# A change to a kernel

A Trainium2 kernel in raw Bass. Each change is traced through the code before it is run; then its result is given, and at the end why.

## The inputs

The reference program's inputs, by name, type and shape:

~~~text
x: float32 [128, 32, 512]
itok_B_78_3631: int32 [128]
itok_B_0_15: int32 [128]
itok_B_2_6: int32 [128]
L0_cond_log_dt: float32 [32]
L0_cond_C: float32 [32, 64, 2]
L0_cond_log_A_real: float32 [32, 64]
L0_cond_A_imag: float32 [32, 64]
L0_cond_D: float32 [32]
L1_cond_weights: float32 [16, 32, 32]
L2_cond_weights: float32 [16, 32, 32]
L3_cond_W_gate: float32 [1376, 512]
L3_cond_W_up: float32 [1376, 512]
L3_cond_W_down: float32 [512, 1376]
L3_cond_A_gate: float32 [1, 16, 16, 512]
L3_cond_B_gate: float32 [1, 16, 1376, 16]
L3_cond_A_up: float32 [1, 16, 16, 512]
L3_cond_B_up: float32 [1, 16, 1376, 16]
L3_cond_A_down: float32 [1, 16, 16, 1376]
L3_cond_B_down: float32 [1, 16, 512, 16]
~~~

## The kernel

This version passes the check below. Parts that the changes do not touch are left out, as marked.

~~~python
import math
from contextlib import ExitStack
import concourse.bass as bass
from concourse import mybir
ALU = mybir.AluOpType
ACT = mybir.ActivationFunctionType
F32 = mybir.dt.float32
F32R = mybir.dt.float32r
I32 = mybir.dt.int32
SP, ACTE = mybir.EngineType.SP, mybir.EngineType.Activation
B, C, T = 128, 32, 512
NS = 64
NCOND = 16
F = 1376
NA, RANK = 16, 16
P = 128
KT = T // P
FT = -(-F // P)
FTAIL = F - (FT - 1) * P
FP = FT * P
UI, UN = 32, T // 32
GB = P // C
NG = 2
BB = NG * GB
TB = BB * C
NBLK = B // BB
WGU = 2 * KT * FP
WCOLS = WGU + FT * T
NWC = 8
WC = WCOLS // NWC
NW0 = 2
NWP = 5
BJ = 2
BCH = [list(range(j, min(j + BJ, FT))) for j in range(0, FT, BJ)]
WA, WAD, WB, WBD = RANK * 2 * KT, RANK * FT, FT * 2 * P, T
XJ = (4, 7)
WBDJ = {1: (0, 1), 2: (2, 3), 3: (4, 5), 4: (6, 7)}
AGJ = {6: (0, 1, 2), 7: (3, 4, 5), 8: (6, 7)}
AGSJ = 9
BDJ = 5
CHJ = {2 * c - 1: c for c in range(2, len(BCH))}
MIXJ = (6, 9)
RESJ = 1
ROUND = 12582912.0
PIC = 3.1415925
C1 = 6.28125
C2 = 2.0 * math.pi - C1
K_ID, K_BLK = 0, 128
K_N = 384
K_T, K_PU, K_PV, K_S = 0, 512, 528, 560
K_PN = 568
UCOLS, VCOLS = C * UN, C * UI
X_SB = UCOLS
X_SBH = UCOLS + C
X_COS = UCOLS + 2 * C
X_CB = X_COS + UCOLS
X_V = X_CB + C
X_N = X_V + VCOLS
def cond_resid_kernel(nc, xT, x, lens, idx, ssm, dskip, cst, cstp, w1t, w2, wall, ta, tad, tb, tbd, out):
    kpad = nc.dram_tensor("kpad", (C, P + T), F32, kind="Internal").ap()
    x1p = nc.dram_tensor("x1p", (B * C, T), F32, kind="Internal").ap()
    tm_d = nc.dram_tensor("tm_d", (NCOND, C, 2, C), F32, kind="Internal").ap()
    x1p_bct = x1p.rearrange("(b c) t -> b c t", c=C)
    ctx = ExitStack()
    with ctx:
        def sem(name):
            return ctx.enter_context(nc.semaphore(name))
        def sbin(stack):
            return lambda name, shape, dt=F32: stack.enter_context(nc.sbuf_tensor(name, shape, dt))
        ps = ctx.enter_context(nc.psum_tensor("ps", [P, 8, 512], F32))
# ... lines 71 to 73 left out
        la = ps[:, 6, :]
# ... lines 75 to 77 left out
        wmp = ps[0:C, 5, :]
        def split_buffers(name, shape):
            hi = sbin(ctx)(name + "_hi", shape, F32R)
            with ExitStack() as raw_only:
                raw = sbin(raw_only)(name + "_raw", shape)
            return hi, raw, sbin(ctx)(name + "_lo", shape, F32R)
        sb = sbin(ctx)
        cs = sb("cs", [P, K_N])
# ... lines 86 to 88 left out
        w_hi, w_raw, w_lo = split_buffers("w", [P, WCOLS])
# ... lines 90 to 96 left out
        xs = sb("xs", [P, X_N])
        kk = sb("kk", [P, X_N])
        ex = sb("ex", [P, UCOLS + VCOLS])
        sm = sb("sm", [P, 24, C])
        zer = sb("zer", [C, P])
        kf = sb("kf", [UN, C, UI])
        wms = sb("wms", [C, NCOND, 2, C])
        w1s = sb("w1s", [C, NCOND, C])
        w2s = sb("w2s", [C, NCOND, C])
        prep.close()
        sb = sbin(conv)
        us = [sb("us_hi", [P, 4, KT * B], F32R), sb("us_lo", [P, 4, KT * B], F32R)]
# ... lines 109 to 111 left out
        ur = sb("ur", [P, 4, KT * B])
# ... lines 113 to 118 left out
        x1s = [sb("x1_hi", [P, T], F32R), sb("x1_lo", [P, T], F32R)]
        x3n = sb("x3n", [P, NG, T])
        xres = sb("xres", [P, NG, T])
        x3s = [sb("x3_hi", [P, KT, TB], F32R), sb("x3_lo", [P, KT, TB], F32R)]
        tsb = sb("tsb", [P, 2, TB])
        th = [sb("t_hi", [P, 2, TB], F32R), sb("t_lo", [P, 2, TB], F32R)]
# ... lines 125 to 129 left out
        io = sb("io", [P, 2, T])
        wbd = sb("wbd", [P, NG, 2, P], F32R)
        names = """pk cst small lens w12 zer kf kst kout wm wms tst u0 u1 tt0 tt1
            a1 dch ph ex tg kuv kps uhi thi usp0 usp1 usp2 usp3 tsp0 tsp1 tsp2 tsp3 whi wlo y0 y1 y2 y3
            ev0 ev1 ev2 ev3 yst0 yst1 done ag aghi aglo adg adhi adlo b0 b1 bhi blo bdg bdhi bdlo wbd
            xin xsum x1hi x1lo x3mm x3n x3t res x3hi x3lo la tm th tl gu silu mul ahi alo down
            tdone tdm tdth tdtl accd evac ost wz""".split() + [f"wl{n}" for n in range(NWC)]
        s = {n: sem("s_" + n) for n in names}
        def at(eng, value):
            return value if isinstance(value, int) else eng.snap(value)
# ... lines 140 to 144 left out
        def load_toeplitz(eng, h, p):
            src = kpad[bass.ds(h, 2), 0:T] if not isinstance(h, int) else kpad[h:h + 2, 0:T]
            src = bass.AP(src.tensor, src.offset, [[1, P], [P + T, 2], [1, T]])
            eng.dma_start(tr[:, 2 * p:2 * p + 2, :], src).then_inc(s[f"tt{p}"], 16)
        def rows_of(b):
            return b // GB, (b % GB) * C, (b % GB + 1) * C
        def entries(engine, i, which, count):
            row = ixs[0:1, bass.ds((i * 2 + which) * BB, BB)]
            _, values = nc.values_load_multi_w_load_instructions(row, engines=(engine,), min_val=0, max_val=count - 1)
            return [bass.ds(v, 1) for v in values]
        def load_ag(eng, e, batches):
            for b in batches:
                eng.dma_start(ag_raw[:, b * WA:(b + 1) * WA], ta[e[b]].rearrange("a p w -> (a p) w")
                              ).then_inc(s["ag"], 16)
        def load_wbd(eng, e, batches):
            for b in batches:
                g, p0, p1 = rows_of(b)
                eng.dma_start(wbd[p0:p1, g, :, p0:p1].bitcast(F32), tm_d[e[b]].rearrange("a c l d -> (a c) l d")
                              ).then_inc(s["wbd"], 16)
        def w_cols(n):
            return slice(n * WC, (n + 1) * WC)
        block = ctx.enter_context(nc.Block())
        @block.sync
        def _(sp):
# ... lines 169 to 184 left out
            sp.wait_ge(s["wms"], 2)
            sp.dma_start(tm_d.rearrange("s c l d -> c s l d"), wms[:]).then_inc(s["tst"], 16)
            first_mixes = entries(SP, 0, 1, NCOND)
            sp.wait_ge(s["wz"], 1)
            sp.wait_ge(s["tst"], 16)
            load_wbd(sp, first_mixes, range(BB))
            def conv_io(it, last):
                nxt = [at(sp, it * 4 + 4 + 2 * p) for p in range(2)]
                here = [at(sp, it * 4 + 2 * p) for p in range(2)]
                for p in range(2):
                    if not last:
                        sp.wait_ge(s[f"usp{2 * p}"], it + 1)
                        sp.wait_ge(s[f"usp{2 * p + 1}"], it + 1)
                        sp.dma_start(ur[:, 2 * p:2 * p + 2, :],
                                     xT[bass.ds(nxt[p], 2)].rearrange("c p w -> p c w")).then_inc(s[f"u{p}"], 16)
                        sp.wait_ge(s[f"tsp{2 * p}"], it + 1)
                        sp.wait_ge(s[f"tsp{2 * p + 1}"], it + 1)
                        load_toeplitz(sp, nxt[p], p)
                    sp.wait_ge(s[f"ev{2 * p}"], it + 1)
                    sp.wait_ge(s[f"ev{2 * p + 1}"], it + 1)
                    sp.dma_start(x1p_bct[:, bass.ds(here[p], 2), :], yo[:, 2 * p:2 * p + 2, :]
                                 ).then_inc(s[f"yst{p}"], 16)
            with sp.Fori(0, C // 4 - 1) as it:
                conv_io(it, False)
            conv_io(C // 4 - 1, True)
            sp.wait_ge(s["yst0"], 16 * C // 4)
            sp.wait_ge(s["yst1"], 16 * C // 4)
            sp.dma_start(io[:, 0, :], x1p[0:P, :]).then_inc(s["xin"], 16)
            sp.wait_ge(s["done"], 3)
            def load_adg(e, free):
                if free is not None:
                    sp.wait_ge(*free)
                for b in range(BB):
                    sp.dma_start(adg_raw[:, b * WAD:(b + 1) * WAD], tad[e[b]].rearrange("a p w -> (a p) w")
                                 ).then_inc(s["adg"], 16)
            def load_b(e, c, free):
                if free is not None:
                    sp.wait_ge(*free)
                o, w = BCH[c][0] * 2 * P, len(BCH[c]) * 2 * P
                for b in range(BB):
                    sp.dma_start(bg_raw[b * RANK:(b + 1) * RANK, c % 2, 0:w],
                                 tb[e[b], :, o:o + w].rearrange("a k w -> (a k) w")).then_inc(s[f"b{c % 2}"], 16)
            def load_bdg(e, free):
                if free is not None:
                    sp.wait_ge(*free)
                for b in range(BB):
                    sp.dma_start(bdg_raw[b * RANK:(b + 1) * RANK, :], tbd[e[b]].rearrange("a k w -> (a k) w")).then_inc(s["bdg"], 16)
            def load_x(i, g, stored=None):
                first = at(sp, i * TB + g * P)
                if stored is not None:
                    sp.wait_ge(s["ost"], stored)
                if g > 0:
                    sp.wait_ge(s["x1lo"], i * NG + g)
                sp.dma_start(io[:, 0, :], x1p[bass.ds(first, P), :]).then_inc(s["xin"], 16)
                sp.dma_start(io[:, 1, :], x[bass.ds(first, P), :]).then_inc(s["xin"], 16)
            def store_out(i):
                first = [at(sp, i * TB + g * P) for g in range(NG)]
                for g in range(NG):
                    sp.wait_ge(s["evac"], (i + 1) * NG + g + 1)
                    sp.dma_start(out[bass.ds(first[g], P), :], io[:, g, :]).then_inc(s["ost"], 16)
            def block_io(i, first, last):
                e = entries(SP, i, 0, NA)
                if first:
                    load_x(0, 1)
                load_b(e, 0, None if first else (s["gu"], (i - 1) * FT + BCH[-2][-1] + 1))
                load_b(e, 1, None if first else (s["gu"], i * FT))
                load_adg(e, None if first else (s["tdone"], i))
                load_bdg(e, None if first else (s["accd"], i))
                if not first:
                    store_out(i - 1)
                for c in range(2, len(BCH)):
                    load_b(e, c, (s["gu"], i * FT + BCH[c - 2][-1] + 1))
                    if c < 4 and not last:
                        load_x(i + 1, c - 2, i * 16 * NG if c == 2 and not first else None)
# ... lines 259 to 265 left out
        def _(pool):
            nc.gpsimd.memset(zer[:], 0.0).then_inc(s["zer"], 1)
            nc.gpsimd.memset(wbd[:].bitcast(F32), 0.0).then_inc(s["wz"], 1)
            for n in range(NWP):
                pool.wait_ge(s["whi"], n + 1)
                nc.gpsimd.tensor_tensor(w_lo[:, w_cols(n)], w_raw[:, w_cols(n)],
                                        w_hi[:, w_cols(n)].bitcast(F32), ALU.subtract).then_inc(s["wlo"], 1)
            def lows(it):
                for k in range(4):
                    pool.wait_ge(s["thi"], it * 4 + k + 1)
                    nc.gpsimd.tensor_tensor(ts_[1][:, k, :], tr[:, k, :], ts_[0][:, k, :].bitcast(F32),
                                            ALU.subtract).then_inc(s[f"tsp{k}"], 1)
            with pool.Fori(0, C // 4) as it:
                lows(it)
            for k in range(4):
                pool.wait_ge(s[f"tsp{k}"], C // 4)
            pool.wait_ge(s["yst0"], 16 * C // 4)
            pool.wait_ge(s["yst1"], 16 * C // 4)
            pool.sem_inc(s["done"], 1)
            pool.wait_ge(s["done"], 3)
            def block_sum(i, g):
                pool.wait_ge(s["xin"], (i * NG + g + 1) * 32)
                nc.gpsimd.tensor_tensor(io[:, 0, :], io[:, 0, :], io[:, 1, :], ALU.add).then_inc(s["xsum"], 1)
                pool.wait_ge(s["x1hi"], i * NG + g + 1)
                nc.gpsimd.tensor_tensor(x1s[1][:], io[:, 0, :], x1s[0][:].bitcast(F32),
                                        ALU.subtract).then_inc(s["x1lo"], 1)
            def ag_low(i):
                pool.wait_ge(s["aghi"], i + 1)
                nc.gpsimd.tensor_tensor(ag_lo[:], ag_raw[:], ag_hi[:].bitcast(F32), ALU.subtract
                                        ).then_inc(s["aglo"], 1)
            def bdg_low(i):
                pool.wait_ge(s["bdhi"], i + 1)
                nc.gpsimd.tensor_tensor(bdg_lo[:], bdg_raw[:], bdg_hi[:].bitcast(F32), ALU.subtract
                                        ).then_inc(s["bdlo"], 1)
            block_sum(0, 0)
            block_sum(0, 1)
            ag_low(0)
            def lows3(i, last):
                for j in range(FT):
                    m = P if j < FT - 1 else FTAIL
                    pool.wait_ge(s["ahi"], i * FT + j + 1)
                    nc.gpsimd.tensor_tensor(ac[1][0:m, j % 2, :], sg[0:m, j % 2, :], ac[0][0:m, j % 2, :].bitcast(F32),
                                            ALU.subtract).then_inc(s["alo"], 1)
                    if j in XJ and not last:
                        block_sum(i + 1, XJ.index(j))
                    if j == BDJ:
                        bdg_low(i)
                    if j == AGSJ and not last:
                        ag_low(i + 1)
            with pool.Fori(0, NBLK - 1) as i:
                lows3(i, False)
            lows3(NBLK - 1, True)
        @block.scalar
        def _(act):
            def w_high(chunks):
                for n in chunks:
                    act.wait_ge(s[f"wl{n}"], 16)
                    nc.scalar.activation(w_hi[:, w_cols(n)], w_raw[:, w_cols(n)], ACT.Copy).then_inc(s["whi"], 1)
# ... lines 324 to 340 left out
            act.dma_start(kpad[:, 0:P - 1], zer[:, 0:P - 1]).then_inc(s["kout"], 16)
            act.wait_ge(s["kf"], 1)
            act.dma_start(kpad[:, P - 1:P - 1 + T].rearrange("h (i j) -> i h j", j=UI), kf[:]).then_inc(s["kout"], 16)
            act.wait_ge(s["kout"], 32)
            for p in range(2):
                load_toeplitz(act, 2 * p, p)
            def highs(it, first):
                for k in range(4):
                    act.wait_ge(s[f"u{k // 2}"], it * 16 + 16)
                    if not first:
                        act.wait_ge(s[f"y{k}"], it)
                    nc.scalar.activation(us[0][:, k, :], ur[:, k, :], ACT.Copy).then_inc(s["uhi"], 1)
                    act.wait_ge(s[f"tt{k // 2}"], it * 16 + 16)
                    nc.scalar.activation(ts_[0][:, k, :], tr[:, k, :], ACT.Copy).then_inc(s["thi"], 1)
            act.wait_ge(s["tst"], 16)
            highs(0, True)
            with act.Fori(1, C // 4) as it:
                highs(it, False)
            for k in range(4):
                act.wait_ge(s[f"y{k}"], C // 4)
            act.sem_inc(s["done"], 1)
            act.wait_ge(s["done"], 3)
            def x1_hi(i, g, first=False):
                act.wait_ge(s["xsum"], i * NG + g + 1)
                if not first:
                    act.wait_ge(s["x3mm"], i * NG + g)
                nc.scalar.activation(x1s[0][:], io[:, 0, :], ACT.Copy).then_inc(s["x1hi"], 1)
            def x3_copy(i, g, first=False):
                act.wait_ge(s["x3mm"], i * NG + g + 1)
                if not first:
                    act.wait_ge(s["res"], i)
                nc.scalar.activation(x3n[:, g, :], x3p[g], ACT.Copy).then_inc(s["x3n"], 1)
            def residual(i):
                act.wait_ge(s["evac"], (i + 1) * NG)
                nc.scalar.activation(xres[:], x3n[:], ACT.Copy).then_inc(s["res"], 1)
            def ag_hi_(i):
                act.wait_ge(s["ag"], (i + 1) * 16 * BB)
                nc.scalar.activation(ag_hi[:], ag_raw[:], ACT.Copy).then_inc(s["aghi"], 1)
            def adg_hi_(i):
                act.wait_ge(s["adg"], (i + 1) * 16 * BB)
                nc.scalar.activation(adg_hi[:], adg_raw[:], ACT.Copy).then_inc(s["adhi"], 1)
            def bdg_hi_(i):
                act.wait_ge(s["bdg"], (i + 1) * 16 * BB)
                nc.scalar.activation(bdg_hi[:], bdg_raw[:], ACT.Copy).then_inc(s["bdhi"], 1)
            def b_hi(i, c):
                w = len(BCH[c]) * 2 * P
                act.wait_ge(s[f"b{c % 2}"], (i * (len(BCH) // 2) + c // 2 + 1) * 16 * BB)
                nc.scalar.activation(bg_hi[:, c % 2, 0:w], bg_raw[:, c % 2, 0:w], ACT.Copy).then_inc(s["bhi"], 1)
            def x3_hi(i):
                for g in range(NG):
                    act.wait_ge(s["x3t"], i * NG + g + 1)
                    nc.scalar.activation(x3s[0][:, :, g * P:(g + 1) * P],
                                         x3p[g].rearrange("p (k n) -> p k n", k=KT), ACT.Copy).then_inc(s["x3hi"], 1)
            def t_hi(i):
                act.wait_ge(s["tm"], i + 1)
                nc.scalar.activation(th[0][:], tsb[:], ACT.Copy).then_inc(s["th"], 1)
            def act_tile(i, j):
                m = P if j < FT - 1 else FTAIL
                act.wait_ge(s["gu"], i * FT + j + 1)
                nc.scalar.activation(sg[0:m, j % 2, :], wk[j % 2][0:m, 0:TB], ACT.Silu).then_inc(s["silu"], 1)
                act.wait_ge(s["mul"], i * FT + j + 1)
                nc.scalar.activation(ac[0][0:m, j % 2, :], sg[0:m, j % 2, :], ACT.Copy).then_inc(s["ahi"], 1)
            x1_hi(0, 0, True)
            x3_copy(0, 0, True)
            x1_hi(0, 1)
            x3_copy(0, 1, True)
            ag_hi_(0)
            b_hi(0, 0)
# ... lines 409 to 453 left out
        def _(dve):
            chain = [0]
            def link(ins):
                chain[0] += 1
                ins.then_inc(s["dch"], 1)
                dve.wait_ge(s["dch"], chain[0])
            V = nc.vector
            dve.wait_ge(s["a1"], 2)
            dve.wait_ge(s["cst"], 32)
            def v(n):
                return sm[:, n, :]
            DT, EA, A_, BI, TH = 0, 1, 2, 3, 4
# ... lines 466 to 470 left out
            def outer(dst, col, powers, n):
                return V.tensor_tensor(dst.rearrange("p (h n) -> p h n", n=n),
                                       v(col).unsqueeze(2).to_broadcast([P, C, n]),
                                       powers.unsqueeze(1).to_broadcast([P, C, n]), ALU.mult)
# ... lines 475 to 492 left out
            for lo, hi, _, top, bottom in parts:
                last = V.tensor_scalar(xs[:, lo:hi], xs[:, lo:hi], top, bottom, ALU.min, ALU.max)
            last.then_inc(s["ph"], 1)
            dve.wait_ge(s["lens"], 16)
            link(V.tensor_copy(lenf[:], leni[:]))
            link(V.tensor_scalar(mk[:], tvals, lenf[:, 0:1], None, ALU.is_lt))
            dve.wait_ge(s["w12"], 32)
            idc = cs[0:C, K_ID:K_ID + C].unsqueeze(1).to_broadcast([C, NCOND, C])
            V.tensor_tensor(w1s[:], w1s[:], idc, ALU.add)
            V.tensor_tensor(w2s[:], w2s[:], idc, ALU.add).then_inc(s["kst"], 1)
            dve.wait_ge(s["a1"], 4)
            OM, RC, EM, A2, I2, ER, EI, GR, GI, TR_, TI = 5, 6, 7, 8, 9, 10, 11, 12, 13, 14, 15
            T1, T2, PP, QQ = 16, 17, 18, 19
            link(V.tensor_scalar(v(OM), v(TH), -1.0, 1.0, ALU.mult, ALU.add))
            link(V.reciprocal(v(RC), v(OM)))
            link(V.scalar_tensor_tensor(out=v(EM), in0=v(TH), scalar=2.0, in1=v(RC), op0=ALU.mult, op1=ALU.mult))
            link(V.tensor_tensor(v(A2), v(EA), v(EA), ALU.mult))
            link(V.tensor_tensor(v(T1), aim, aim, ALU.mult))
            link(V.tensor_tensor(v(A2), v(A2), v(T1), ALU.add))
            link(V.reciprocal(v(I2), v(A2)))
            dve.wait_ge(s["tg"], 1)
            sb_, cb, sbh = xs[:, X_SB:X_SB + C], xs[:, X_CB:X_CB + C], xs[:, X_SBH:X_SBH + C]
            link(V.tensor_tensor(v(T1), sbh, sbh, ALU.mult))
            link(V.tensor_tensor(v(ER), v(EM), cb, ALU.mult))
            link(V.scalar_tensor_tensor(out=v(ER), in0=v(T1), scalar=-2.0, in1=v(ER), op0=ALU.mult, op1=ALU.add))
            link(V.scalar_tensor_tensor(out=v(EI), in0=v(EM), scalar=1.0, in1=sb_, op0=ALU.add, op1=ALU.mult))
            link(V.tensor_tensor(v(T1), v(EI), aim, ALU.mult))
            link(V.tensor_tensor(v(T2), v(ER), v(EA), ALU.mult))
            link(V.tensor_tensor(v(T1), v(T1), v(T2), ALU.subtract))
            link(V.tensor_tensor(v(GR), v(T1), v(I2), ALU.mult))
            link(V.tensor_tensor(v(T1), v(EI), v(EA), ALU.mult))
            link(V.tensor_tensor(v(T2), v(ER), aim, ALU.mult))
            link(V.tensor_tensor(v(T1), v(T1), v(T2), ALU.add))
            link(V.scalar_tensor_tensor(out=v(GI), in0=v(T1), scalar=-1.0, in1=v(I2), op0=ALU.mult, op1=ALU.mult))
            link(V.tensor_tensor(v(T1), cr, v(GR), ALU.mult))
            link(V.tensor_tensor(v(T2), ci, v(GI), ALU.mult))
            link(V.tensor_tensor(v(TR_), v(T1), v(T2), ALU.subtract))
            link(V.tensor_tensor(v(T1), cr, v(GI), ALU.mult))
            link(V.tensor_tensor(v(T2), ci, v(GR), ALU.mult))
            link(V.tensor_tensor(v(TI), v(T1), v(T2), ALU.add))
            sre, sim = csp[:, K_S:K_S + 1], csp[:, K_S + 1:K_S + 2]
            link(V.tensor_scalar(v(T1), v(TI), sim, None, ALU.mult))
            link(V.scalar_tensor_tensor(out=v(PP), in0=v(TR_), scalar=sre, in1=v(T1), op0=ALU.mult, op1=ALU.subtract))
            link(V.tensor_scalar(v(T2), v(TR_), sim, None, ALU.mult))
            link(V.scalar_tensor_tensor(out=v(QQ), in0=v(TI), scalar=sre, in1=v(T2), op0=ALU.mult, op1=ALU.add))
            us3, uc3 = kk[:, 0:UCOLS].rearrange("p (h n) -> p h n", n=UN), kk[:, UCOLS:2 * UCOLS].rearrange("p (h n) -> p h n", n=UN)
            V.tensor_tensor(us3, xs[:, 0:UCOLS].rearrange("p (h n) -> p h n", n=UN),
                            v(QQ).unsqueeze(2).to_broadcast([P, C, UN]), ALU.mult)
            link(V.tensor_tensor(uc3, xs[:, X_COS:X_COS + UCOLS].rearrange("p (h n) -> p h n", n=UN),
                                 v(PP).unsqueeze(2).to_broadcast([P, C, UN]), ALU.mult))
            link(V.tensor_tensor(kk[:, 0:UCOLS], kk[:, UCOLS:2 * UCOLS], kk[:, 0:UCOLS], ALU.subtract))
            V.tensor_tensor(kk[:, 0:UCOLS], kk[:, 0:UCOLS], ex[:, 0:UCOLS], ALU.mult)
            V.tensor_tensor(xs[:, X_V:X_N], xs[:, X_V:X_N], ex[:, UCOLS:], ALU.mult).then_inc(s["kuv"], 1)
            dve.wait_ge(s["wms"], 1)
            V.tensor_tensor(wms[:, :, 1, :].bitcast(F32R), wmp.rearrange("c (s d) -> c s d", d=C),
                            wms[:, :, 0, :], ALU.subtract).then_inc(s["wms"], 1)
            dve.wait_ge(s["kps"], 1)
            for n in range(2):
                last = V.tensor_scalar(kf[:].rearrange("i h j -> i (h j)")[:, n * 512:(n + 1) * 512], kp[n], 2.0,
                                       None, ALU.mult)
            link(last)
            dve.wait_ge(s["small"], 32)
            d0 = kf[0:1, :, 0:1].rearrange("i h j -> i (h j)")
            V.tensor_tensor(d0, d0, dsk[:], ALU.add).then_inc(s["kf"], 1)
            def w_low(chunks):
                for n in chunks:
                    dve.wait_ge(s["whi"], n + 1)
                    V.tensor_tensor(w_lo[:, w_cols(n)], w_raw[:, w_cols(n)],
                                    w_hi[:, w_cols(n)].bitcast(F32), ALU.subtract).then_inc(s["wlo"], 1)
            def evac(it, first):
                def u_low(k):
                    dve.wait_ge(s["uhi"], it * 4 + k + 1)
                    V.tensor_tensor(us[1][:, k, :], ur[:, k, :], us[0][:, k, :].bitcast(F32),
                                    ALU.subtract).then_inc(s[f"usp{k}"], 1)
                def out_of_psum(k):
                    dve.wait_ge(s[f"y{k}"], it + 1)
                    if not first:
                        dve.wait_ge(s[f"yst{k // 2}"], it * 16)
                    V.tensor_tensor(yo[:, k, :], yp[k], mk[:], ALU.mult).then_inc(s[f"ev{k}"], 1)
                u_low(0)
                u_low(1)
                u_low(2)
                out_of_psum(0)
                u_low(3)
                out_of_psum(1)
                if first:
                    w_low(range(NWP, NWC))
                out_of_psum(2)
                out_of_psum(3)
            evac(0, True)
# ... lines 583 to 590 left out
            def x3_lo(i):
                for g in range(NG):
                    dve.wait_ge(s["x3hi"], i * NG + g + 1)
                    V.tensor_tensor(x3s[1][:, :, g * P:(g + 1) * P], x3p[g].rearrange("p (k n) -> p k n", k=KT),
                                    x3s[0][:, :, g * P:(g + 1) * P].bitcast(F32), ALU.subtract
                                    ).then_inc(s["x3lo"], 1)
            def t_mask(i):
                dve.wait_ge(s["la"], i + 1)
                V.tensor_tensor(tsb[:], la.rearrange("p (u n) -> p u n", u=2),
                                blk.unsqueeze(1).to_broadcast([P, 2, TB]), ALU.mult).then_inc(s["tm"], 1)
            def t_low(i):
                dve.wait_ge(s["th"], i + 1)
                V.tensor_tensor(th[1][:], tsb[:], th[0][:].bitcast(F32), ALU.subtract).then_inc(s["tl"], 1)
            def b_low(i, c):
                w = len(BCH[c]) * 2 * P
                dve.wait_ge(s["bhi"], i * len(BCH) + c + 1)
                V.tensor_tensor(bg_lo[:, c % 2, 0:w], bg_raw[:, c % 2, 0:w],
                                bg_hi[:, c % 2, 0:w].bitcast(F32), ALU.subtract).then_inc(s["blo"], 1)
            def adg_low(i):
                dve.wait_ge(s["adhi"], i + 1)
                V.tensor_tensor(adg_lo[:], adg_raw[:], adg_hi[:].bitcast(F32), ALU.subtract
                                ).then_inc(s["adlo"], 1)
            def act_mul(i, j):
                m = P if j < FT - 1 else FTAIL
                dve.wait_ge(s["silu"], i * FT + j + 1)
                V.tensor_tensor(sg[0:m, j % 2, :], sg[0:m, j % 2, :], wk[j % 2][0:m, TB:2 * TB], ALU.mult
                                ).then_inc(s["mul"], 1)
            b_low(0, 0)
            x3_lo(0)
            t_mask(0)
            t_low(0)
# ... lines 622 to 651 left out
        @block.tensor
        def _(pe):
            mm = nc.tensor.matmul
            pe.wait_ge(s["kst"], 1)
            for c in range(NCOND):
                last = mm(wmp[:, c * C:(c + 1) * C], w1s[:, c, :], w2s[:, c, :], start=True, stop=True)
            last.then_inc(s["wm"], 1)
            pe.wait_ge(s["kuv"], 1)
            for h in range(C):
                n, o = h // (C // 2), h % (C // 2) * UI
                last = mm(kp[n][:, o:o + UI], kk[:, h * UN:(h + 1) * UN],
                          xs[:, X_V + h * UI:X_V + (h + 1) * UI], start=True, stop=True)
            last.then_inc(s["kps"], 1)
            PASSES = ((0, 0), (0, 1), (1, 0))
            def conv_block(it, first):
                for k in range(4):
                    pe.wait_ge(s[f"usp{k}"], it + 1)
                    pe.wait_ge(s[f"tsp{k}"], it + 1)
                    if not first:
                        pe.wait_ge(s[f"ev{k}"], it)
                    for c in range(KT):
                        for a, b in PASSES:
                            last = mm(yp[k][:, c * P:T], us[a][:, k, c * P:(c + 1) * P], ts_[b][:, k, 0:T - c * P],
                                      start=(c == 0 and a + b == 0), stop=(c == KT - 1 and a == 1))
                    last.then_inc(s[f"y{k}"], 1)
            conv_block(0, True)
            with pe.Fori(1, C // 4) as it:
                conv_block(it, False)
            pe.wait_ge(s["wlo"], NWC)
            def mix(i, g):
                pe.wait_ge(s["x1lo"], i * NG + g + 1)
                pe.wait_ge(s["wbd"], (i + 1) * 16 * BB)
                for n, (a, b) in enumerate(PASSES):
                    last = mm(x3p[g], wbd[:, g, a, :], x1s[b][:], start=(n == 0), stop=(n == 2))
                last.then_inc(s["x3mm"], 1)
            def transposes(i, g):
                pe.wait_ge(s["x3n"], i * NG + g + 1)
                for k in range(KT):
                    last = nc.tensor.transpose(x3p[g][:, k * P:(k + 1) * P], x3n[:, g, k * P:(k + 1) * P], ident)
                last.then_inc(s["x3t"], 1)
            def lora_a(i):
                for u in range(2):
                    for k in range(KT):
                        for a, b in PASSES:
                            w = (ag_hi[:], ag_lo[:])[a].rearrange("p (n w) -> p n w", w=2 * KT)[:, :, u * KT + k]
                            last = mm(la[:, u * TB:(u + 1) * TB], w, x3s[b][:, k, :],
                                      start=(u == 0 and k == 0 and a + b == 0), stop=(k == KT - 1 and a == 1),
                                      skip_group_check=True)
                last.then_inc(s["la"], 1)
            def gate_up(i, j):
                m = P if j < FT - 1 else FTAIL
                c = j // BJ
                out_ = [wk[j % 2][0:m, u * TB:(u + 1) * TB] for u in range(2)]
                for u in range(2):
                    for k in range(KT):
                        for a, b in PASSES:
                            mm(out_[u], wgu[a][:, u, k, j * P:j * P + m], x3s[b][:, k, :],
                               start=(u == 0 and k == 0 and a + b == 0), stop=False, skip_group_check=True)
                if j == 0:
                    pe.wait_ge(s["tl"], i + 1)
                if j % BJ == 0:
                    pe.wait_ge(s["blo"], i * len(BCH) + c + 1)
                for u in range(2):
                    for a, b in PASSES:
                        o = (j % BJ * 2 + u) * P
                        rows = (bg_hi[:, c % 2, o:o + m], bg_lo[:, c % 2, o:o + m])[a]
                        last = mm(out_[u], rows, th[b][:, u, :],
                                  start=False, stop=(u == 1 and a == 1), skip_group_check=True)
                last.then_inc(s["gu"], 1)
# ... lines 721 to 725 left out
                def project(a, b):
                    for g in range(NG):
                        mm(acc[g], act_[a][:, g * P:(g + 1) * P], wdn[b][0:m, j, :],
                           start=(j == 0 and a + b == 0), stop=False, skip_group_check=True)
# ... lines 730 to 739 left out
            def lora_b_down(i):
                for g in range(NG):
                    for a, b in PASSES:
                        rows = (bdg_hi[:], bdg_lo[:])[b]
                        last = mm(acc[g], tdt[a][:, g * P:(g + 1) * P], rows, start=False, stop=(a == 1),
                                  skip_group_check=True)
                last.then_inc(s["accd"], 1)
            for g in range(NG):
                mix(0, g)
                transposes(0, g)
            pe.wait_ge(s["x3lo"], NG)
            pe.wait_ge(s["aglo"], 1)
            lora_a(0)
            gate_up(0, 0)
            def pe_block(i, last):
                for j in range(1, FT):
                    if j >= 2:
                        pe.wait_ge(s["mul"], i * FT + j - 1)
                    gate_up(i, j)
                    if j == 1:
                        pe.wait_ge(s["evac"], (i + 1) * NG)
                    if j - 1 in MIXJ and not last:
                        transposes(i + 1, MIXJ.index(j - 1))
                    pe.wait_ge(s["ahi"], i * FT + j)
                    down(i, j - 1)
                    if j in MIXJ and not last:
                        mix(i + 1, MIXJ.index(j))
                pe.wait_ge(s["ahi"], i * FT + FT)
                down(i, FT - 1)
                if not last:
                    pe.wait_ge(s["x3lo"], i * NG + 2 * NG)
                    pe.wait_ge(s["aglo"], i + 2)
                    lora_a(i + 1)
                if not last:
                    pe.wait_ge(s["mul"], i * FT + FT)
                    gate_up(i + 1, 0)
                pe.wait_ge(s["tdtl"], i + 1)
                pe.wait_ge(s["bdlo"], i + 1)
                lora_b_down(i)
# ... lines 779 to 781 left out
def kernel(**inputs):
# ... lines 783 to 788 left out
    xT = x.transpose(1, 2, 0).reshape(C, KT, P, B)[:, :, ::-1].transpose(0, 2, 1, 3).reshape(C, P, KT * B)
    def twice(a):
        return np.concatenate([a.T, a.T], axis=0)
    ssm = np.stack([twice(g["L0_cond_log_A_real"]), twice(g["L0_cond_A_imag"]), twice(g["L0_cond_C"][..., 0]),
                    twice(g["L0_cond_C"][..., 1]), np.broadcast_to(g["L0_cond_log_dt"], (P, C))], axis=1)
    cst = np.zeros((P, K_N), np.float32)
# ... lines 795 to 807 left out
    def hidden(w):
        o = np.zeros((P, KT, FP), np.float32)
        o[:, :, :F] = w.T.reshape(KT, P, F).transpose(1, 0, 2)
        return o.reshape(P, KT * FP)
# ... lines 812 to 834 left out
    for name, a in arrays.items():
        a = np.ascontiguousarray(a)
        feeds["in_" + name] = a
        args.append(nc.dram_tensor("in_" + name, a.shape, mb.dt.from_np(a.dtype), kind="ExternalInput").ap())
    args.append(nc.dram_tensor("out_x", (B * C, T), mb.dt.from_np(np.dtype("float32")), kind="ExternalOutput").ap())
# ... lines 840 to 843 left out
~~~

## The check

Each version is built for the chip and then run in the instruction-level simulator with its race detector on. The run must end, and the outputs must be finite and agree with the reference within bounds. A version can fail by a data race, a semaphore race, a deadlock, NaN or inf, wrong values, a read of memory that it has not written, or a refusal by the build. The simulator fills memory that was never written with NaN and refuses most reads of bytes that still belong to an earlier tile.

## Change 1, to the kernel above

~~~diff
--- before.py
+++ after.py
@@ -29,7 +29,7 @@
 NWC = 8
 WC = WCOLS // NWC
 NW0 = 2
-NWP = 5
+NWP = 4
 BJ = 2
 BCH = [list(range(j, min(j + BJ, FT))) for j in range(0, FT, BJ)]
 WA, WAD, WB, WBD = RANK * 2 * KT, RANK * FT, FT * 2 * P, T
@@ -130,7 +130,7 @@
         io = sb("io", [P, 2, T])
         wbd = sb("wbd", [P, NG, 2, P], F32R)
         names = """pk cst small lens w12 zer kf kst kout wm wms tst u0 u1 tt0 tt1
-            a1 dch ph ex tg kuv kps uhi thi usp0 usp1 usp2 usp3 tsp0 tsp1 tsp2 tsp3 whi wlo y0 y1 y2 y3
+            a1 dch ph ex tg kuv kps uhi thi usp0 usp1 usp2 usp3 tsp0 tsp1 tsp2 tsp3 whi wlo wlv y0 y1 y2 y3
             ev0 ev1 ev2 ev3 yst0 yst1 done ag aghi aglo adg adhi adlo b0 b1 bhi blo bdg bdhi bdlo wbd
             xin xsum x1hi x1lo x3mm x3n x3t res x3hi x3lo la tm th tl gu silu mul ahi alo down
             tdone tdm tdth tdtl accd evac ost wz""".split() + [f"wl{n}" for n in range(NWC)]
@@ -188,15 +188,21 @@
             sp.wait_ge(s["wz"], 1)
             sp.wait_ge(s["tst"], 16)
             load_wbd(sp, first_mixes, range(BB))
-            def conv_io(it, last):
+            def conv_io(it, first, last):
                 nxt = [at(sp, it * 4 + 4 + 2 * p) for p in range(2)]
                 here = [at(sp, it * 4 + 2 * p) for p in range(2)]
+                def load_u(p):
+                    sp.wait_ge(s[f"usp{2 * p}"], it + 1)
+                    sp.wait_ge(s[f"usp{2 * p + 1}"], it + 1)
+                    sp.dma_start(ur[:, 2 * p:2 * p + 2, :],
+                                 xT[bass.ds(nxt[p], 2)].rearrange("c p w -> p c w")).then_inc(s[f"u{p}"], 16)
+                if first:
+                    load_u(0)
+                    load_u(1)
                 for p in range(2):
                     if not last:
-                        sp.wait_ge(s[f"usp{2 * p}"], it + 1)
-                        sp.wait_ge(s[f"usp{2 * p + 1}"], it + 1)
-                        sp.dma_start(ur[:, 2 * p:2 * p + 2, :],
-                                     xT[bass.ds(nxt[p], 2)].rearrange("c p w -> p c w")).then_inc(s[f"u{p}"], 16)
+                        if not first:
+                            load_u(p)
                         sp.wait_ge(s[f"tsp{2 * p}"], it + 1)
                         sp.wait_ge(s[f"tsp{2 * p + 1}"], it + 1)
                         load_toeplitz(sp, nxt[p], p)
@@ -204,9 +210,10 @@
                     sp.wait_ge(s[f"ev{2 * p + 1}"], it + 1)
                     sp.dma_start(x1p_bct[:, bass.ds(here[p], 2), :], yo[:, 2 * p:2 * p + 2, :]
                                  ).then_inc(s[f"yst{p}"], 16)
-            with sp.Fori(0, C // 4 - 1) as it:
-                conv_io(it, False)
-            conv_io(C // 4 - 1, True)
+            conv_io(0, True, False)
+            with sp.Fori(1, C // 4 - 1) as it:
+                conv_io(it, False, False)
+            conv_io(C // 4 - 1, False, True)
             sp.wait_ge(s["yst0"], 16 * C // 4)
             sp.wait_ge(s["yst1"], 16 * C // 4)
             sp.dma_start(io[:, 0, :], x1p[0:P, :]).then_inc(s["xin"], 16)
@@ -245,7 +252,8 @@
             def block_io(i, first, last):
                 e = entries(SP, i, 0, NA)
                 if first:
-                    load_x(0, 1)
+                    sp.dma_start(xres[:, 0, :], x1p[P:2 * P, :]).then_inc(s["xin"], 16)
+                    sp.dma_start(xres[:, 1, :], x[P:2 * P, :]).then_inc(s["xin"], 16)
                 load_b(e, 0, None if first else (s["gu"], (i - 1) * FT + BCH[-2][-1] + 1))
                 load_b(e, 1, None if first else (s["gu"], i * FT))
                 load_adg(e, None if first else (s["tdone"], i))
@@ -266,10 +274,20 @@
         def _(pool):
             nc.gpsimd.memset(zer[:], 0.0).then_inc(s["zer"], 1)
             nc.gpsimd.memset(wbd[:].bitcast(F32), 0.0).then_inc(s["wz"], 1)
-            for n in range(NWP):
+            pool.wait_ge(s["w12"], 32)
+            pool.wait_ge(s["cst"], 32)
+            idc = cs[0:C, K_ID:K_ID + C].unsqueeze(1).to_broadcast([C, NCOND, C])
+            nc.gpsimd.tensor_tensor(w1s[:], w1s[:], idc, ALU.add).then_inc(s["kst"], 1)
+            nc.gpsimd.tensor_tensor(w2s[:], w2s[:], idc, ALU.add).then_inc(s["kst"], 1)
+            def w_low(n):
                 pool.wait_ge(s["whi"], n + 1)
-                nc.gpsimd.tensor_tensor(w_lo[:, w_cols(n)], w_raw[:, w_cols(n)],
-                                        w_hi[:, w_cols(n)].bitcast(F32), ALU.subtract).then_inc(s["wlo"], 1)
+                nc.gpsimd.tensor_tensor(w_lo[:, w_cols(n)], w_raw[:, w_cols(n)], w_hi[:, w_cols(n)].bitcast(F32),
+                                        ALU.subtract).then_inc(s["wlo"], 1)
+            w_low(0)
+            pool.wait_ge(s["tg"], 1)
+            nc.gpsimd.tensor_tensor(xs[:, X_V:X_N], xs[:, X_V:X_N], ex[:, UCOLS:], ALU.mult).then_inc(s["kuv"], 1)
+            for n in range(1, NWP):
+                w_low(n)
             def lows(it):
                 for k in range(4):
                     pool.wait_ge(s["thi"], it * 4 + k + 1)
@@ -297,9 +315,9 @@
                 pool.wait_ge(s["bdhi"], i + 1)
                 nc.gpsimd.tensor_tensor(bdg_lo[:], bdg_raw[:], bdg_hi[:].bitcast(F32), ALU.subtract
                                         ).then_inc(s["bdlo"], 1)
-            block_sum(0, 0)
-            block_sum(0, 1)
             ag_low(0)
+            for n in range(NWP + 2, NWC):
+                w_low(n)
             def lows3(i, last):
                 for j in range(FT):
                     m = P if j < FT - 1 else FTAIL
@@ -341,18 +359,21 @@
             act.dma_start(kpad[:, 0:P - 1], zer[:, 0:P - 1]).then_inc(s["kout"], 16)
             act.wait_ge(s["kf"], 1)
             act.dma_start(kpad[:, P - 1:P - 1 + T].rearrange("h (i j) -> i h j", j=UI), kf[:]).then_inc(s["kout"], 16)
+            for k in range(4):
+                act.wait_ge(s[f"u{k // 2}"], 16)
+                nc.scalar.activation(us[0][:, k, :], ur[:, k, :], ACT.Copy).then_inc(s["uhi"], 1)
             act.wait_ge(s["kout"], 32)
+            act.wait_ge(s["tst"], 16)
             for p in range(2):
                 load_toeplitz(act, 2 * p, p)
             def highs(it, first):
                 for k in range(4):
-                    act.wait_ge(s[f"u{k // 2}"], it * 16 + 16)
                     if not first:
+                        act.wait_ge(s[f"u{k // 2}"], it * 16 + 16)
                         act.wait_ge(s[f"y{k}"], it)
-                    nc.scalar.activation(us[0][:, k, :], ur[:, k, :], ACT.Copy).then_inc(s["uhi"], 1)
+                        nc.scalar.activation(us[0][:, k, :], ur[:, k, :], ACT.Copy).then_inc(s["uhi"], 1)
                     act.wait_ge(s[f"tt{k // 2}"], it * 16 + 16)
                     nc.scalar.activation(ts_[0][:, k, :], tr[:, k, :], ACT.Copy).then_inc(s["thi"], 1)
-            act.wait_ge(s["tst"], 16)
             highs(0, True)
             with act.Fori(1, C // 4) as it:
                 highs(it, False)
@@ -360,11 +381,11 @@
                 act.wait_ge(s[f"y{k}"], C // 4)
             act.sem_inc(s["done"], 1)
             act.wait_ge(s["done"], 3)
-            def x1_hi(i, g, first=False):
+            def x1_hi(i, g, first=False, xin=io):
                 act.wait_ge(s["xsum"], i * NG + g + 1)
                 if not first:
                     act.wait_ge(s["x3mm"], i * NG + g)
-                nc.scalar.activation(x1s[0][:], io[:, 0, :], ACT.Copy).then_inc(s["x1hi"], 1)
+                nc.scalar.activation(x1s[0][:], xin[:, 0, :], ACT.Copy).then_inc(s["x1hi"], 1)
             def x3_copy(i, g, first=False):
                 act.wait_ge(s["x3mm"], i * NG + g + 1)
                 if not first:
@@ -402,7 +423,7 @@
                 nc.scalar.activation(ac[0][0:m, j % 2, :], sg[0:m, j % 2, :], ACT.Copy).then_inc(s["ahi"], 1)
             x1_hi(0, 0, True)
             x3_copy(0, 0, True)
-            x1_hi(0, 1)
+            x1_hi(0, 1, xin=xres)
             x3_copy(0, 1, True)
             ag_hi_(0)
             b_hi(0, 0)
@@ -458,6 +479,10 @@
                 ins.then_inc(s["dch"], 1)
                 dve.wait_ge(s["dch"], chain[0])
             V = nc.vector
+            def w_low(n):
+                dve.wait_ge(s["whi"], n + 1)
+                V.tensor_tensor(w_lo[:, w_cols(n)], w_raw[:, w_cols(n)], w_hi[:, w_cols(n)].bitcast(F32),
+                                ALU.subtract).then_inc(s["wlv"], 1)
             dve.wait_ge(s["a1"], 2)
             dve.wait_ge(s["cst"], 32)
             def v(n):
@@ -496,69 +521,58 @@
             dve.wait_ge(s["lens"], 16)
             link(V.tensor_copy(lenf[:], leni[:]))
             link(V.tensor_scalar(mk[:], tvals, lenf[:, 0:1], None, ALU.is_lt))
-            dve.wait_ge(s["w12"], 32)
-            idc = cs[0:C, K_ID:K_ID + C].unsqueeze(1).to_broadcast([C, NCOND, C])
-            V.tensor_tensor(w1s[:], w1s[:], idc, ALU.add)
-            V.tensor_tensor(w2s[:], w2s[:], idc, ALU.add).then_inc(s["kst"], 1)
             dve.wait_ge(s["a1"], 4)
             OM, RC, EM, A2, I2, ER, EI, GR, GI, TR_, TI = 5, 6, 7, 8, 9, 10, 11, 12, 13, 14, 15
-            T1, T2, PP, QQ = 16, 17, 18, 19
+            T1, T2, PP, QQ, XA, XB = 16, 17, 18, 19, 20, 22
+            pair = lambda n: sm[:, n:n + 2, :]
+            twice = lambda a: a.unsqueeze(1).to_broadcast([P, 2, C])
+            V.tensor_tensor(v(A2), v(EA), v(EA), ALU.mult)
+            V.tensor_tensor(v(T1), aim, aim, ALU.mult)
             link(V.tensor_scalar(v(OM), v(TH), -1.0, 1.0, ALU.mult, ALU.add))
+            V.tensor_tensor(v(A2), v(A2), v(T1), ALU.add)
             link(V.reciprocal(v(RC), v(OM)))
+            V.reciprocal(v(I2), v(A2))
             link(V.scalar_tensor_tensor(out=v(EM), in0=v(TH), scalar=2.0, in1=v(RC), op0=ALU.mult, op1=ALU.mult))
-            link(V.tensor_tensor(v(A2), v(EA), v(EA), ALU.mult))
-            link(V.tensor_tensor(v(T1), aim, aim, ALU.mult))
-            link(V.tensor_tensor(v(A2), v(A2), v(T1), ALU.add))
-            link(V.reciprocal(v(I2), v(A2)))
             dve.wait_ge(s["tg"], 1)
             sb_, cb, sbh = xs[:, X_SB:X_SB + C], xs[:, X_CB:X_CB + C], xs[:, X_SBH:X_SBH + C]
-            link(V.tensor_tensor(v(T1), sbh, sbh, ALU.mult))
+            V.tensor_tensor(v(T1), sbh, sbh, ALU.mult)
+            V.scalar_tensor_tensor(out=v(EI), in0=v(EM), scalar=1.0, in1=sb_, op0=ALU.add, op1=ALU.mult)
             link(V.tensor_tensor(v(ER), v(EM), cb, ALU.mult))
             link(V.scalar_tensor_tensor(out=v(ER), in0=v(T1), scalar=-2.0, in1=v(ER), op0=ALU.mult, op1=ALU.add))
-            link(V.scalar_tensor_tensor(out=v(EI), in0=v(EM), scalar=1.0, in1=sb_, op0=ALU.add, op1=ALU.mult))
-            link(V.tensor_tensor(v(T1), v(EI), aim, ALU.mult))
-            link(V.tensor_tensor(v(T2), v(ER), v(EA), ALU.mult))
-            link(V.tensor_tensor(v(T1), v(T1), v(T2), ALU.subtract))
-            link(V.tensor_tensor(v(GR), v(T1), v(I2), ALU.mult))
-            link(V.tensor_tensor(v(T1), v(EI), v(EA), ALU.mult))
-            link(V.tensor_tensor(v(T2), v(ER), aim, ALU.mult))
-            link(V.tensor_tensor(v(T1), v(T1), v(T2), ALU.add))
-            link(V.scalar_tensor_tensor(out=v(GI), in0=v(T1), scalar=-1.0, in1=v(I2), op0=ALU.mult, op1=ALU.mult))
-            link(V.tensor_tensor(v(T1), cr, v(GR), ALU.mult))
-            link(V.tensor_tensor(v(T2), ci, v(GI), ALU.mult))
-            link(V.tensor_tensor(v(TR_), v(T1), v(T2), ALU.subtract))
-            link(V.tensor_tensor(v(T1), cr, v(GI), ALU.mult))
-            link(V.tensor_tensor(v(T2), ci, v(GR), ALU.mult))
-            link(V.tensor_tensor(v(TI), v(T1), v(T2), ALU.add))
+            V.tensor_tensor(pair(XA), pair(ER), twice(aim), ALU.mult)
+            link(V.tensor_tensor(pair(XB), pair(ER), twice(v(EA)), ALU.mult))
+            V.tensor_tensor(v(GR), v(XA + 1), v(XB), ALU.subtract)
+            link(V.scalar_tensor_tensor(out=v(GI), in0=v(XB + 1), scalar=-1.0, in1=v(XA), op0=ALU.mult, op1=ALU.subtract))
+            link(V.tensor_tensor(pair(GR), pair(GR), twice(v(I2)), ALU.mult))
+            V.tensor_tensor(pair(XA), pair(GR), twice(cr), ALU.mult)
+            link(V.tensor_tensor(pair(XB), pair(GR), twice(ci), ALU.mult))
+            V.tensor_tensor(v(TR_), v(XA), v(XB + 1), ALU.subtract)
+            link(V.tensor_tensor(v(TI), v(XA + 1), v(XB), ALU.add))
             sre, sim = csp[:, K_S:K_S + 1], csp[:, K_S + 1:K_S + 2]
-            link(V.tensor_scalar(v(T1), v(TI), sim, None, ALU.mult))
-            link(V.scalar_tensor_tensor(out=v(PP), in0=v(TR_), scalar=sre, in1=v(T1), op0=ALU.mult, op1=ALU.subtract))
+            V.tensor_scalar(v(T1), v(TI), sim, None, ALU.mult)
             link(V.tensor_scalar(v(T2), v(TR_), sim, None, ALU.mult))
+            V.scalar_tensor_tensor(out=v(PP), in0=v(TR_), scalar=sre, in1=v(T1), op0=ALU.mult, op1=ALU.subtract)
             link(V.scalar_tensor_tensor(out=v(QQ), in0=v(TI), scalar=sre, in1=v(T2), op0=ALU.mult, op1=ALU.add))
+            dve.wait_ge(s["wms"], 1)
+            V.tensor_tensor(wms[:, :, 1, :].bitcast(F32R), wmp.rearrange("c (s d) -> c s d", d=C),
+                            wms[:, :, 0, :], ALU.subtract).then_inc(s["wms"], 1)
             us3, uc3 = kk[:, 0:UCOLS].rearrange("p (h n) -> p h n", n=UN), kk[:, UCOLS:2 * UCOLS].rearrange("p (h n) -> p h n", n=UN)
             V.tensor_tensor(us3, xs[:, 0:UCOLS].rearrange("p (h n) -> p h n", n=UN),
                             v(QQ).unsqueeze(2).to_broadcast([P, C, UN]), ALU.mult)
             link(V.tensor_tensor(uc3, xs[:, X_COS:X_COS + UCOLS].rearrange("p (h n) -> p h n", n=UN),
                                  v(PP).unsqueeze(2).to_broadcast([P, C, UN]), ALU.mult))
             link(V.tensor_tensor(kk[:, 0:UCOLS], kk[:, UCOLS:2 * UCOLS], kk[:, 0:UCOLS], ALU.subtract))
-            V.tensor_tensor(kk[:, 0:UCOLS], kk[:, 0:UCOLS], ex[:, 0:UCOLS], ALU.mult)
-            V.tensor_tensor(xs[:, X_V:X_N], xs[:, X_V:X_N], ex[:, UCOLS:], ALU.mult).then_inc(s["kuv"], 1)
-            dve.wait_ge(s["wms"], 1)
-            V.tensor_tensor(wms[:, :, 1, :].bitcast(F32R), wmp.rearrange("c (s d) -> c s d", d=C),
-                            wms[:, :, 0, :], ALU.subtract).then_inc(s["wms"], 1)
-            dve.wait_ge(s["kps"], 1)
+            V.tensor_tensor(kk[:, 0:UCOLS], kk[:, 0:UCOLS], ex[:, 0:UCOLS], ALU.mult).then_inc(s["kuv"], 1)
+            w_low(NWP)
             for n in range(2):
+                dve.wait_ge(s["kps"], n + 1)
                 last = V.tensor_scalar(kf[:].rearrange("i h j -> i (h j)")[:, n * 512:(n + 1) * 512], kp[n], 2.0,
                                        None, ALU.mult)
             link(last)
             dve.wait_ge(s["small"], 32)
             d0 = kf[0:1, :, 0:1].rearrange("i h j -> i (h j)")
             V.tensor_tensor(d0, d0, dsk[:], ALU.add).then_inc(s["kf"], 1)
-            def w_low(chunks):
-                for n in chunks:
-                    dve.wait_ge(s["whi"], n + 1)
-                    V.tensor_tensor(w_lo[:, w_cols(n)], w_raw[:, w_cols(n)],
-                                    w_hi[:, w_cols(n)].bitcast(F32), ALU.subtract).then_inc(s["wlo"], 1)
+            w_low(NWP + 1)
             def evac(it, first):
                 def u_low(k):
                     dve.wait_ge(s["uhi"], it * 4 + k + 1)
@@ -569,14 +583,17 @@
                     if not first:
                         dve.wait_ge(s[f"yst{k // 2}"], it * 16)
                     V.tensor_tensor(yo[:, k, :], yp[k], mk[:], ALU.mult).then_inc(s[f"ev{k}"], 1)
-                u_low(0)
-                u_low(1)
-                u_low(2)
-                out_of_psum(0)
-                u_low(3)
+                if first:
+                    for k in range(4):
+                        u_low(k)
+                    out_of_psum(0)
+                else:
+                    u_low(0)
+                    u_low(1)
+                    u_low(2)
+                    out_of_psum(0)
+                    u_low(3)
                 out_of_psum(1)
-                if first:
-                    w_low(range(NWP, NWC))
                 out_of_psum(2)
                 out_of_psum(3)
             evac(0, True)
@@ -615,6 +632,11 @@
                 dve.wait_ge(s["silu"], i * FT + j + 1)
                 V.tensor_tensor(sg[0:m, j % 2, :], sg[0:m, j % 2, :], wk[j % 2][0:m, TB:2 * TB], ALU.mult
                                 ).then_inc(s["mul"], 1)
+            for g, xin in enumerate((io, xres)):
+                dve.wait_ge(s["xin"], (g + 1) * 32)
+                V.tensor_tensor(xin[:, 0, :], xin[:, 0, :], xin[:, 1, :], ALU.add).then_inc(s["xsum"], 1)
+                dve.wait_ge(s["x1hi"], g + 1)
+                V.tensor_tensor(x1s[1][:], xin[:, 0, :], x1s[0][:].bitcast(F32), ALU.subtract).then_inc(s["x1lo"], 1)
             b_low(0, 0)
             x3_lo(0)
             t_mask(0)
@@ -652,16 +674,17 @@
         @block.tensor
         def _(pe):
             mm = nc.tensor.matmul
-            pe.wait_ge(s["kst"], 1)
+            pe.wait_ge(s["kst"], 2)
             for c in range(NCOND):
                 last = mm(wmp[:, c * C:(c + 1) * C], w1s[:, c, :], w2s[:, c, :], start=True, stop=True)
             last.then_inc(s["wm"], 1)
-            pe.wait_ge(s["kuv"], 1)
+            pe.wait_ge(s["kuv"], 2)
             for h in range(C):
                 n, o = h // (C // 2), h % (C // 2) * UI
                 last = mm(kp[n][:, o:o + UI], kk[:, h * UN:(h + 1) * UN],
                           xs[:, X_V + h * UI:X_V + (h + 1) * UI], start=True, stop=True)
-            last.then_inc(s["kps"], 1)
+                if (h + 1) % (C // 2) == 0:
+                    last.then_inc(s["kps"], 1)
             PASSES = ((0, 0), (0, 1), (1, 0))
             def conv_block(it, first):
                 for k in range(4):
@@ -677,7 +700,6 @@
             conv_block(0, True)
             with pe.Fori(1, C // 4) as it:
                 conv_block(it, False)
-            pe.wait_ge(s["wlo"], NWC)
             def mix(i, g):
                 pe.wait_ge(s["x1lo"], i * NG + g + 1)
                 pe.wait_ge(s["wbd"], (i + 1) * 16 * BB)
@@ -750,7 +772,10 @@
             pe.wait_ge(s["x3lo"], NG)
             pe.wait_ge(s["aglo"], 1)
             lora_a(0)
+            pe.wait_ge(s["wlo"], NWP)
+            pe.wait_ge(s["wlv"], 2)
             gate_up(0, 0)
+            pe.wait_ge(s["wlo"], NWC - 2)
             def pe_block(i, last):
                 for j in range(1, FT):
                     if j >= 2:
~~~

### Trace

1. Hunks in order.
 - `NWP` goes 5 to 4, and semaphore `wlv` is added.
 - SP `conv_io` gains `first`. Trip 0 is peeled and issues both `ur` loads up front (`u0`, `u1`, `usp*`).
 - SP `block_io(first)`: `load_x(0, 1)` becomes two DMAs into `xres` on `xin`.
 - Pool now does the `w1s`/`w2s` adds (`kst` twice), `w_low(0)`, the `xs[X_V:X_N]` product (`kuv`), then `w_low(1..3)`. After `done` it does `w_low(6)` and `w_low(7)`. Both `block_sum(0, g)` go.
 - Act copies `us[0]` for trip 0 before the `kout` wait, the `tst` wait precedes `load_toeplitz`, and `x1_hi(0, 1)` reads `xres`.
 - DVE: `sm` arithmetic is paired (slots 20 to 23), many `link`s are dropped, the `wms` step is earlier, `w_low(4)` and `w_low(5)` signal `wlv`, and block 0's `xsum`/`x1lo` move here.
 - PE waits `kst` 2, `kuv` 2, splits `kps` into two increments, and waits `wlo` 4, `wlv` 2, then `wlo` 6.

2. Weight lows. Pool increments `wlo` for chunks 0,1,2,3,6,7, six in all, which is `NWC - 2`. DVE increments `wlv` for 4 and 5. WCOLS = 11264 + 5632 = 16896 and WC = 2112. `gate_up(0, 0)` reaches column 7*1408 + 128 = 9984, inside chunk 4 (8448 to 10560). `wlo` >= 4 comes from one engine's first four signalled instructions. All gate/up columns end at 11264, inside chunk 5, and chunks 6 and 7 hold only down weights, covered by `wlo` >= 6.

3. Could `w_low(4)` on DVE, before `kf`, deadlock with Act? Act waits `kf` at the printed line after the zero-pad DMA. The old `evac(0, True)` needed `whi` = 8 before the conv could end, and the printed Act lines from there to `done` hold no `w_high` call. So all eight `whi` come in the omitted part before the `kf` wait. No cycle shows in printed lines.

4. `kst` and `kuv`. `kst` >= 2 needs both Pool adds. `kuv` gets one increment from Pool and one from DVE, and PE waits for 2, the total, so neither alone can meet it. Pool's product waits `tg` and touches only columns 1120 to 2143, while DVE reads below 1120. The writer of `ex` is omitted.

5. DVE arithmetic with fewer links. Is any result read before a signalled instruction behind it was awaited? `A2`, `T1` precede `link(OM)` and are read after it. `A2` sum precedes `link(RC)`, then `I2` reads it. `EI` and `T1` precede `link(ER)`. `pair(XA)` precedes `link(pair(XB))`. `GR` precedes `link(GI)`. `TR_` precedes `link(TI)`, `T1` precedes `link(T2)`, and `PP` precedes `link(QQ)`. The strict FIFO DVE queue places each behind an awaited successor.
 Algebra: GR = EI*aim - ER*EA and GI = -EI*EA - ER*aim, both times I2, as before. TR_ = cr*GR - ci*GI and TI = cr*GI + ci*GR also match. Slots 22 and 23 fit in 24.

6. `kps`: h = 15 and h = 31 increment it. `kp[n]` spans columns 0 to 511, a full bank, so DVE reads of `kp[0]` and PE writes to `kp[1]` cannot share one. The exact bank line is omitted.

7. Early `us[0]` writes before `kout` 32 and `tst`. Prep memory is reused by conv. `us_hi` and `us_lo` take the first 16384 bytes. In prep, `xs` and `kk` are 8576 bytes each, 17152 together, before `ex`, `sm`, `zer`, `kf`, `wms`. So the pair falls on `xs`/`kk` and anything allocated earlier. PE's last read of them is covered by `kps` 2, then `kf` 1, which Act awaits. Writes of `ts_` still follow `tst`. With stack allocation this holds.

8. SP trip 0. Both `load_u` wait for `usp0..3` >= 1. DVE now runs all four `u_low` before `out_of_psum(0)`, and Act supplies four `uhi` without needing a new load. `u0` goes from 16 to 32 only after `usp0`, `usp1`, hence after Act's waits for 16. The peeled trip, 1 to 6, and trip 7 make eight.

9. Block 0 inputs. Before `done`, SP issues `sp.dma_start(io[:, 0, :], x1p[0:P, :]).then_inc(s["xin"], 16)`. The other 16 for g = 0, the `x` half in `io[:, 1, :]`, is issued in omitted lines. DVE then does `dve.wait_ge(s["xin"], (g + 1) * 32)`, so 32 for g = 0 and 64 for g = 1.
 Old code issued the g = 1 loads through `load_x(0, 1)`, whose `sp.wait_ge(s["x1lo"], i * NG + g)` demanded `x1lo` >= 1. That made the g = 0 `xin` wait pass before any g = 1 increment existed. The new DMAs into `xres` have no such wait.

10. Does anything else hold them back? After the `io[:, 0, :]` DMA, SP waits only `done` >= 3. Those three come from Pool, Act and DVE; the printed Pool and Act ones need `tsp*`, `yst*` and `y*`, not `xin`. Then `entries` loads registers and the two `xres` DMAs go out. At that point `xin` may be 16, with the `io[:, 0, :]` transfer in flight. Increments of `xres[:, 0, :]` may land before all those of `io[:, 0, :]` and bring `xin` to 32. DVE then adds `io[:, 0, :]` before its bytes landed.
 Does the common SP queue order them? The Trainium skill's DMA page says completion is not FIFO per issuing engine, and warns that two in-flight DMAs sharing one semaphore can fill each other's count. So the wait for 32 can be met by the wrong increments.

11. Remaining places. `x1s[1]` for g = 1 is rewritten after `x1hi` 2, which follows `x3mm` 1, so `mix(0, 0)` is finished. `residual` writes `xres` only behind Act's wait for `mul`, which DVE raises after its reads. `load_x(1, 0)` waits on `gu`, which depends on `x1lo` 2. Block 1 `xsum` comes from Pool behind `ahi`, ordered after DVE's two increments.

12. Weighing. The arithmetic, weight lows and reused memory close. The `xin` wait for 32 does not: four DMAs share one semaphore, and removal of the `x1lo` wait lets the last two overlap the second. The omitted SP lines could hold a wait, but the old `load_x` carried its own. The race detector is expected to report a semaphore race on `xin`; the matching data race on `io[:, 0, :]` comes behind it.

Verdict before the run: it fails with a semaphore race (chance of passing: 17 in 100).

### Result

The version failed with a semaphore race.

~~~text
SemaphoreRace: DVE (I-2568) waits for semaphore $161 s_xin >= 32, which can be met by SP (I-387) (incremented it to 32) and also by SP (I-463) (incremented it to 64): on hardware the wait may pass after either.
~~~

## Trying a fix

Step 10 names it: DVE's wait (I-2568) for `s_xin` >= 32 can be met by I-387, reaching 32, or with help from I-463, reaching 64, likely the second `xres` load. SP must await 32 before issuing either; `x1lo` stays out of it.

~~~diff
--- before.py
+++ after.py
@@ -253,4 +253,5 @@
                 e = entries(SP, i, 0, NA)
                 if first:
+                    sp.wait_ge(s["xin"], 32)
                     sp.dma_start(xres[:, 0, :], x1p[P:2 * P, :]).then_inc(s["xin"], 16)
                     sp.dma_start(xres[:, 1, :], x[P:2 * P, :]).then_inc(s["xin"], 16)
~~~

With SP held until 32, both `xres` increments are ordered after the two that DVE's first wait counts, so 64 can only follow 32. Block 1's loads still follow `gu`, which needs `x1lo` 2. A deadlock would need the `x` half of `io` issued later on SP, in left-out lines, which is unlikely since the message counts 32 before 64. A hidden fault in the reused memory or the thinned `link` chain is the main remaining risk. Chance of passing: 82 in 100.

The patched version passed the check.

The run confirms that ordering both `xres` loads behind `xin` 32 cures the fault; the patched version was not run on a chip. It gives up overlap: SP now holds those loads, and the `load_b` calls after them, until `io` has both halves. "SP must await 32" is too strong, since a separate semaphore would also serve. The reason given against a deadlock does not hold, since any four loads of 16 bring the count to 32 before 64. The kernel above gives a better one: its `load_x(0, 1)` stood at this place and waited for `x1lo` 1, which needs both halves of `io`, and it passes, so the `x` half cannot come later on SP.

## Why change 1 failed

For a wait for at least a count, an increment that it does not count is safe when it is ordered after the wait, or after the increments that the wait counted. This is a settled rule of the race check, and the `xres` increments met neither condition. Before the change `load_x(0, 1)` met the first through its `x1lo` wait; the patched version meets the second.

A run on a chip could go wrong too: the Trainium skill's DMA page warns that two DMAs in flight on one semaphore can fill each other's count, so DVE may add `io` before its bytes land. This was not run on a chip.

The trace in hindsight. The verdict before the run was right. Steps 9 and 10 decided it, and both hold.

Step 10's example has the `xres[:, 0, :]` load bring `xin` to 32; the message instead pairs the increment to 32 with the one to 64, by the same mechanism. Step 9's placement of the `x` half in left-out lines is sound: no printed line issues it, and the kernel above, which passes, needs it to bring `xin` to 32. Steps 3, 4, 6, 7, 10 and 11 also lean on left-out lines. The patched version keeps the changes of steps 2 to 8 and passed, so those doubts are closed for the check. The data race on `io[:, 0, :]` expected in step 12 was not reported; its cause is gone in the patched version.

To carry over. When a load is given its own buffer and its old guarded helper is dropped, list the waits that went with the helper. If the load still increments a shared DMA semaphore, check that no smaller wait on it can be pending; otherwise order the load after the increments which that wait counts, or give it its own semaphore and recount later waits.
